# A change to a kernel

A Trainium2 kernel in Tile for eight cores. Each change is traced through the code before it is run; then its result is given, and at the end why.

## The inputs

From the reference program:

~~~python
kernel_name = 'mk_decoder_preln_d1_seqx_r4_38d478'
~~~

The reference program's inputs, by name, type and shape, before any split over the cores:

~~~text
x: bfloat16 [4, 512, 512]
ctx_1024: bfloat16 [4, 512, 256]
L0_attn_W_DKV_w: bfloat16 [128, 512]
L0_attn_W_DKV_b: bfloat16 [128]
L0_attn_W_UK_w: bfloat16 [2048, 128]
L0_attn_W_UK_b: bfloat16 [2048]
L0_attn_W_UV_w: bfloat16 [2048, 128]
L0_attn_W_UV_b: bfloat16 [2048]
L0_attn_W_KR_w: bfloat16 [64, 128]
L0_attn_W_KR_b: bfloat16 [64]
L0_attn_W_DQ_w: bfloat16 [384, 512]
L0_attn_W_DQ_b: bfloat16 [384]
L0_attn_W_UQ_w: bfloat16 [2048, 384]
L0_attn_W_UQ_b: bfloat16 [2048]
L0_attn_W_QR_w: bfloat16 [64, 128]
L0_attn_W_QR_b: bfloat16 [64]
L0_attn_W_O_w: bfloat16 [512, 2048]
L0_attn_W_O_b: bfloat16 [512]
L0_xattn_Wq: bfloat16 [128, 256]
L0_xattn_bq: bfloat16 [128]
L0_xattn_Wk: bfloat16 [128, 256]
L0_xattn_bk: bfloat16 [128]
L0_ffn_router_w: bfloat16 [8, 512]
L0_ffn_wg: bfloat16 [8, 512, 352]
L0_ffn_wu: bfloat16 [8, 512, 352]
L0_ffn_wd: bfloat16 [8, 352, 512]
L0_ffn_sg: bfloat16 [512, 704]
L0_ffn_su: bfloat16 [512, 704]
L0_ffn_sd: bfloat16 [704, 512]
~~~

## The kernel

This version passes the check below. Lines that stand in the diff are not repeated here, as marked.

~~~python
import concourse.bass as bass
import concourse.tile as tile
from concourse import mybir
F32 = mybir.dt.float32
BF = mybir.dt.bfloat16
F16 = mybir.dt.float16
F32R = mybir.dt.float32r
ALU = mybir.AluOpType
ACT = mybir.ActivationFunctionType
AX = mybir.AxisListType
ALL8 = ("core_a", "core_b", "hbm")
BATCH = ("core_a", "core_b")
NH = 16
E, H = 8, 352
HS = 704
def input_shard_spec():
    return {
        "x": (BATCH, None, None),
        "ctx_1024": (BATCH, None, None),
        "L0_attn_W_UV_w": (ALL8, None),
        "L0_attn_W_UV_b": (ALL8,),
        "L0_attn_W_O_w": (None, ALL8),
    }
def kernel(tc, ins, outs):
    nc = tc.nc
    out = outs[0]
    I = {k.replace("L0_attn_", "").replace("L0_xattn_", "x").replace("L0_ffn_", "f"): v for k, v in ins.items()}
    from contextlib import ExitStack
    with ExitStack() as es:
        es.enter_context(nc.allow_non_contiguous_dma(reason="small bias columns"))
        sb = es.enter_context(tc.sbuf_pool(name="sb", bufs=1))
        wk = es.enter_context(tc.sbuf_pool(name="wk", bufs=2))
        ps = es.enter_context(tc.psum_pool(name="ps", bufs=2))
        off_pe = nc.tensor.snap((nc.tensor.partition_id() % 2) * 256)
        half_pl = nc.gpsimd.snap(nc.gpsimd.partition_id() % 2)
        wuq = sb.tile([128, NH, 384], BF, name="wuq", tag="wq")
        wuk = sb.tile([128, NH, 128], BF, name="wuk", tag="wuk")
        wuv = sb.tile([128, 2, 128], BF, name="wuv")
        wo = sb.tile([128, 4, 256], BF, name="wo")
        bq = sb.tile([128, NH], BF, name="bq")
        bv = sb.tile([128, 2], BF, name="bv")
        xraw = sb.tile([128, 4, 512], BF, name="xraw", tag="r4a")
# ... lines 43 to 82 stand in the diff
        su = sb.tile([128, 4, HS], BF, name="su")
        sd = sb.tile([128, 6, 512], BF, name="sd")
        nc.sync.dma_start(out=sg[:], in_=I["fsg"][:, :].rearrange("(c p) h -> p c h", p=128))
        nc.sync.dma_start(out=su[:], in_=I["fsu"][:, :].rearrange("(c p) h -> p c h", p=128))
        nc.sync.dma_start(out=sd[:, 0:5, :], in_=I["fsd"][0:640, :].rearrange("(c p) d -> p c d", p=128))
        nc.sync.dma_start(out=sd[0:64, 5, :], in_=I["fsd"][640:704, :])
        EW = 2 * 4 * H + 3 * 512
        def load_experts(w, e0, n):
            for i in range(n):
                e = e0 + i
                nc.sync.dma_start(out=w[:, i, 0:4 * H].rearrange("p (c h) -> p c h", c=4), in_=I["fwg"][e].rearrange("(c p) h -> p c h", p=128))
                nc.sync.dma_start(out=w[:, i, 4 * H:8 * H].rearrange("p (c h) -> p c h", c=4), in_=I["fwu"][e].rearrange("(c p) h -> p c h", p=128))
                nc.sync.dma_start(out=w[:, i, 8 * H:8 * H + 1024].rearrange("p (c d) -> p c d", c=2), in_=I["fwd"][e, 0:256, :].rearrange("(c p) d -> p c d", p=128))
                nc.sync.dma_start(out=w[0:96, i, 8 * H + 1024:], in_=I["fwd"][e, 256:352, :])
        weA = sb.tile([128, EA, EW], BF, name="weA")
        load_experts(weA, 0, EA)
        idf = sb.tile([128, 128], F32, name="idf")
        nc.gpsimd.memset(idf[:], 0.0)
        nc.gpsimd.affine_select(out=idf[:], in_=idf[:], compare_op=ALU.not_equal, fill=1.0, base=0,
                                pattern=[[-1, 128]], channel_multiplier=1)
        idb = sb.tile([128, 128], BF, name="idb")
        nc.vector.tensor_copy(idb[:], idf[:])
        idh = sb.tile([128, 128], F16, name="idh")
        nc.vector.tensor_copy(idh[:], idf[:])
        ones = sb.tile([128, 128], F16, name="ones")
        nc.gpsimd.memset(ones[:], 1.0)
        nhalf = sb.tile([128, 4], F32, name="nhalf")
        nc.gpsimd.memset(nhalf[:], -0.5)
        def p_s():
            return ps.tile([128, 2, 512], F32, name="p_s", tag="s", bufs=2)
        def p_a():
            return ps.tile([128, 512], F32, name="p_a", tag="a", bufs=2)
        def p_t(dt):
            return ps.tile([128, 1024], dt, name="p_t", tag="t", bufs=2)
        mm = nc.tensor.matmul
        G8 = [list(range(8))]
        def ln_stats(srcs, name):
            nt = len(srcs)
            mv = sb.tile([128, nt, 2], F32, name=name + "_mv")
            ve = sb.tile([128, nt], F32, name=name + "_ve")
            rs = sb.tile([128, nt], F32, name=name + "_rs")
            for t, src in enumerate(srcs):
                st = wk.tile([128, 6], F32, name="bnst", bufs=4)
                nc.vector.bn_stats(out=st[:], in_=src)
                nc.vector.bn_aggr(out=mv[:, t, :], in_=st[:])
# ... lines 128 to 196 stand in the diff
            if h % 2 == 0:
                nc.vector.tensor_copy(A[:, h, :], p[:, 0:384])
# ... lines 199 to 318 stand in the diff
                if 0 <= i - 3 < NH:
# ... lines 320 to 325 stand in the diff
                    st_norm(i - 1)
                if 0 <= i - 3 < NH:
# ... lines 328 to 387 stand in the diff
            for c in range(4):
                mm(p[:, 0:8], lhsT=x2T[:, c, t * 128:(t + 1) * 128], rhs=rwT[:, c, :], start=(c == 0), stop=(c == 3))
            nm = wk.tile([128, 1], F32, name="nm")
            nc.vector.tensor_reduce(out=nm[:], in_=p[:, 0:8], axis=AX.X, op=ALU.max, negate=True)
            ex = wk.tile([128, 8], F32, name="ex")
            sm = wk.tile([128, 1], F32, name="sm")
            nc.scalar.activation(ex[:], p[:, 0:8], ACT.Exp, bias=nm[:], accum_out=sm[:])
            rsm = wk.tile([128, 1], F32, name="rsm")
            nc.vector.reciprocal(rsm[:], sm[:])
            gs = wk.tile([128, 8], F32, name="gs")
            nc.vector.tensor_scalar_mul(gs[:], ex[:], rsm[:])
            top = wk.tile([128, 8], F32, name="top")
            nc.vector.max(out=top[:], in_=gs[:])
            mk = wk.tile([128, 8], F32, name="mk")
            dm = wk.tile([128, 1], F32, name="dm")
            nc.vector.scalar_tensor_tensor(out=mk[:], in0=gs[:], scalar=top[:, 1:2], in1=gs[:], op0=ALU.is_ge, op1=ALU.mult, accum_out=dm[:])
            dm2 = wk.tile([128, 1], F32, name="dm2")
            nc.vector.tensor_scalar_add(dm2[:], dm[:], 1e-20)
            rdm = wk.tile([128, 1], F32, name="rdm")
            nc.vector.reciprocal(rdm[:], dm2[:])
            nc.vector.tensor_scalar_mul(gate[:, t, :], mk[:], rdm[:])
        def ffn_half(wgt, wut, nh, tag):
            chunks = [(o, min(128, nh - o)) for o in range(0, nh, 128)]
            act = wk.tile([128, len(chunks), 256], BF, name="act", tag="act", bufs=2)
            for j, (o, n) in enumerate(chunks):
                p = p_a()
                for i, w in enumerate((wgt, wut)):
                    for c in range(4):
                        mm(p[0:n, i * 256:(i + 1) * 256], lhsT=w[:, c, o:o + n], rhs=x2T[:, c, :], start=(c == 0), stop=(c == 3))
                sl = wk.tile([128, 256], BF, name="sl", bufs=3)
                nc.scalar.activation(sl[0:n, :], p[0:n, 0:256], ACT.Silu)
                nc.vector.tensor_tensor(out=act[0:n, j, :], in0=p[0:n, 256:512], in1=sl[0:n, :], op=ALU.mult)
            return act, chunks
        acc = x2
        a, chunks = ffn_half(sg, su, HS, "sh")
        p = p_s()
        for t in range(2):
            for j, (o, n) in enumerate(chunks):
                mm(p[:, t, :], lhsT=a[0:n, j, t * 128:(t + 1) * 128], rhs=sd[0:n, j, :], start=(j == 0), stop=(j == len(chunks) - 1))
            nc.vector.tensor_tensor(out=acc[:, t, :], in0=p[:, t, :], in1=acc[:, t, :], op=ALU.add)
        res = sb.tile([128, 2, 512], BF, name="res", tag="r4a")
        for e in range(E):
            wge, wue, wde = ew(e)
            a, chunks = ffn_half(wge, wue, H, "ex")
            p = p_s()
            for t in range(2):
                for j, (o, n) in enumerate(chunks):
                    mm(p[:, t, :], lhsT=a[0:n, j, t * 128:(t + 1) * 128], rhs=wde[0:n, j, :], start=(j == 0), stop=(j == len(chunks) - 1))
                dst = res if e == E - 1 else acc
                nc.vector.scalar_tensor_tensor(out=dst[:, t, :], in0=p[:, t, :], scalar=gate[:, t, e:e + 1], in1=acc[:, t, :], op0=ALU.mult, op1=ALU.add)
        every = sb.tile([128, 8, 1024], BF, name="every", tag="allB")
        with tc.collective(replica_groups=G8, shared_outs=[every[:]], sems=1) as cc:
            (s,) = cc.sems
            cc.remote_dma_broadcast_einops(every[:], res[:].rearrange("p t d -> p (t d)"), remote_sem=s, repeat="R p f -> S p R f")
            cc.wait_inc(s, 16, acquire=[every[:]])
        nc.sync.dma_start(out=out[:, :, :].rearrange("b (h t p) d -> p (b h) t d", h=2, t=2),
                          in_=every[:].rearrange("p r (t d) -> p r t d", t=2))
~~~

## The check

Each version is built for the chip and then run in the instruction-level simulator with its race detector on. The run must end, and the outputs must be finite and agree with the reference within bounds. A version can fail by a data race, a semaphore race, a deadlock, NaN or inf, wrong values, a read of memory that it has not written, or a refusal by the build. The simulator fills memory that was never written with NaN and refuses most reads of bytes that still belong to an earlier tile. Tile gives a tile its slot at its first write; tiles of one tag take their slots in the order in which the code first writes them, while other ready work may be reordered; a deadlock over slots is found when the kernel is built. The race detector takes semaphore waits and drains, with what follows from them, as order. Queue order serves between TensorE's matmuls and transposes, except in the row-tile case below; on another engine it does not order a compute instruction's write after an earlier compute instruction's read, whatever the distance. It also counts as data races, when nothing orders them, two engines on one PSUM bank and 32-partition quadrant, reads included; two matmuls from different row tiles of one tiling mode into one bank and quadrant; and two Pool instructions in which different Q7 cores both read or both write the same 16 partitions, the cores being counted from each operand's start partition. A wait on an engine's compute instruction covers its earlier compute instructions. Most reads of SBUF or PSUM bytes last written under another tensor's name are refused, padding included.

## Change 1, to the kernel above

~~~diff
--- before.py
+++ after.py
@@ -43,40 +43,38 @@
         ctx = sb.tile([128, 4, 256], BF, name="ctx", tag="ctx")
         wdkv = sb.tile([128, 512], BF, name="wdkv")
         wdq = sb.tile([128, 3, 512], BF, name="wdq", tag="wdq")
-        bdkv = sb.tile([128, 1], BF, name="bdkv")
-        bdq = sb.tile([128, 3], BF, name="bdq")
+        xbb = sb.tile([128, 2], BF, name="xbb")
         bo = sb.tile([128, 512], BF, name="bo")
         xwq = sb.tile([128, 256], BF, name="xwq")
         xwk = sb.tile([128, 256], BF, name="xwk")
-        xbq = sb.tile([128, 1], BF, name="xbq")
-        xbk = sb.tile([128, 1], BF, name="xbk")
         rw = sb.tile([8, 512], BF, name="rw")
         def pcol(v):
             return v[:].rearrange("(c p) -> p c", p=128)
         UQ = I["W_UQ_w"][:, :].rearrange("(h p) c -> p h c", p=128)
         UK = I["W_UK_w"][:, :].rearrange("(h p) c -> p h c", p=128)
         X = I["x"][0, :, :].rearrange("(t p) d -> p t d", p=128)
+        bcol = sb.tile([128, 8], F32, name="bcol")
         nc.sync.dma_start(out=xraw[:, 0:2], in_=X[:, 0:2])
         nc.scalar.dma_start(out=xraw[:, 2:4], in_=X[:, 2:4])
+        nc.gpsimd.dma_start(out=bcol[:, 0:1], in_=pcol(I["W_DKV_b"]))
+        nc.gpsimd.dma_start(out=bcol[:, 1:4], in_=pcol(I["W_DQ_b"]))
         nc.sync.dma_start(out=wdkv[:], in_=I["W_DKV_w"][:, :])
         nc.scalar.dma_start(out=wdq[:], in_=I["W_DQ_w"][:, :].rearrange("(c p) d -> p c d", p=128))
         nc.sync.dma_start(out=wuk[:], in_=UK)
-        nc.scalar.dma_start(out=wuq[:, 0:4], in_=UQ[:, 0:4])
+        nc.scalar.dma_start(out=bq[:], in_=pcol(I["W_UQ_b"]))
+        nc.sync.dma_start(out=wuq[:, 0:4], in_=UQ[:, 0:4])
+        nc.sync.dma_start(out=wo[:], in_=I["W_O_w"][:, :].rearrange("(c p) d -> p c d", p=128))
+        nc.sync.dma_start(out=wuv[:], in_=I["W_UV_w"][:, :].rearrange("(h p) c -> p h c", p=128))
+        nc.sync.dma_start(out=bv[:], in_=pcol(I["W_UV_b"]))
         nc.sync.dma_start(out=wuq[:, 4:8], in_=UQ[:, 4:8])
-        nc.sync.dma_start(out=bdkv[:], in_=pcol(I["W_DKV_b"]))
-        nc.sync.dma_start(out=bdq[:], in_=pcol(I["W_DQ_b"]))
-        nc.sync.dma_start(out=bq[:], in_=pcol(I["W_UQ_b"]))
         nc.sync.dma_start(out=wuq[:, 8:12], in_=UQ[:, 8:12])
         nc.sync.dma_start(out=wuq[:, 12:16], in_=UQ[:, 12:16])
+        nc.sync.dma_start(out=bo[:], in_=I["W_O_b"][:].partition_broadcast(128))
         nc.sync.dma_start(out=ctx[:], in_=I["ctx_1024"][0, :, :].rearrange("(t p) d -> p t d", p=128))
         nc.sync.dma_start(out=xwq[:], in_=I["xWq"][:, :])
         nc.sync.dma_start(out=xwk[:], in_=I["xWk"][:, :])
-        nc.sync.dma_start(out=xbq[:], in_=pcol(I["xbq"]))
-        nc.sync.dma_start(out=xbk[:], in_=pcol(I["xbk"]))
-        nc.sync.dma_start(out=wo[:], in_=I["W_O_w"][:, :].rearrange("(c p) d -> p c d", p=128))
-        nc.sync.dma_start(out=wuv[:], in_=I["W_UV_w"][:, :].rearrange("(h p) c -> p h c", p=128))
-        nc.sync.dma_start(out=bv[:], in_=pcol(I["W_UV_b"]))
-        nc.sync.dma_start(out=bo[:], in_=I["W_O_b"][:].partition_broadcast(128))
+        nc.sync.dma_start(out=xbb[:, 0:1], in_=pcol(I["xbq"]))
+        nc.sync.dma_start(out=xbb[:, 1:2], in_=pcol(I["xbk"]))
         nc.sync.dma_start(out=rw[:], in_=I["frouter_w"][:, :])
         EA = 5
         sg = sb.tile([128, 4, HS], BF, name="sg")
@@ -128,69 +126,67 @@
             nc.vector.tensor_scalar_add(ve[:], mv[:, :, 1], 1e-5)
             nc.gpsimd.tensor_tensor(out=rs[:], in0=ve[:], in1=nhalf[:, 0:nt], op=ALU.pow)
             return mv, rs
+        ET = mybir.EngineType
+        tiles = {}
         wdkvT = sb.tile([128, 4, 128], F32R, name="wdkvT", tag="wdkvT")
-        pt = p_t(BF)
-        for c in range(4):
-            nc.tensor.transpose(pt[:, c * 128:(c + 1) * 128], wdkv[:, c * 128:(c + 1) * 128], idb[:])
-        nc.scalar.copy(wdkvT[:].rearrange("p c k -> p (c k)"), pt[:, 0:512])
         wdqT = sb.tile([128, 4, 384], F32R, name="wdqT", tag="wdqT")
-        for cc2 in range(2):
+        xT = sb.tile([128, 4, 512], F32R, name="xT", tag="xT")
+        cqT = sb.tile([128, 3, 256], F32R, name="cqT")
+        ckvT = sb.tile([128, 512], F32R, name="ckvT")
+        ckv = sb.tile([128, 4, 128], F16, name="ckv")
+        A = sb.tile([128, NH, 384], F32R, name="A", tag="bigA")
+        qbs = sb.tile([128, NH], F32, name="qbs")
+        scale = 1.0 / (128.0 ** 0.5)
+        def st_wdkvT():
+            pt = p_t(BF)
+            for c in range(4):
+                nc.tensor.transpose(pt[:, c * 128:(c + 1) * 128], wdkv[:, c * 128:(c + 1) * 128], idb[:])
+            nc.scalar.copy(wdkvT[:].rearrange("p c k -> p (c k)"), pt[:, 0:512])
+        def st_wdqT(g):
             pt = p_t(BF)
             for k in range(2):
                 for j in range(3):
-                    c = cc2 * 2 + k
+                    c = g * 2 + k
                     nc.tensor.transpose(pt[:, (k * 3 + j) * 128:(k * 3 + j + 1) * 128], wdq[:, j, c * 128:(c + 1) * 128], idb[:])
-            nc.scalar.copy(wdqT[:, cc2 * 2:cc2 * 2 + 2, :].rearrange("p c k -> p (c k)"), pt[:, 0:768])
-        xT = sb.tile([128, 4, 512], F32R, name="xT", tag="xT")
-        for g in range(2):
-            mv, rs = ln_stats([xraw[:, 2 * g + k, :] for k in range(2)], f"l1{g}")
-            mrs = sb.tile([128, 2], F32, name=f"l1_mrs{g}")
-            nc.vector.scalar_tensor_tensor(out=mrs[:], in0=mv[:, :, 0], scalar=-1.0, in1=rs[:], op0=ALU.mult, op1=ALU.mult)
-            for k in range(2):
-                t = 2 * g + k
-                xn = sb.tile([128, 512], F32, name=f"l1_n{t}", tag=f"xn{t}")
-                if k == 0:
-                    nc.vector.tensor_scalar(out=xn[:], in0=xraw[:, t, :], scalar1=mv[:, k, 0:1], scalar2=rs[:, k:k + 1],
-                                            op0=ALU.subtract, op1=ALU.mult)
-                else:
-                    nc.scalar.activation(xn[:], xraw[:, t, :], ACT.Identity, bias=mrs[:, k:k + 1], scale=rs[:, k:k + 1])
-                p = p_a()
-                for c in range(4):
-                    nc.tensor.transpose(p[:, c * 128:(c + 1) * 128], xn[:, c * 128:(c + 1) * 128], idf[:])
-                dst, srcp = xT[:, :, t * 128:(t + 1) * 128], p[:].rearrange("p (c q) -> p c q", c=4)
-                if k == 0:
-                    nc.vector.tensor_copy(dst, srcp)
-                else:
-                    nc.scalar.copy(dst, srcp)
-        bcol = sb.tile([128, 8], F32, name="bcol")
-        nc.gpsimd.tensor_copy(bcol[:, 0:1], bdkv[:])
-        nc.gpsimd.tensor_copy(bcol[:, 1:4], bdq[:])
-        nc.gpsimd.tensor_copy(bcol[:, 4:5], xbq[:])
-        nc.gpsimd.tensor_copy(bcol[:, 5:6], xbk[:])
-        cqT = sb.tile([128, 3, 256], F32R, name="cqT")
-        for j in range(3):
+            nc.scalar.copy(wdqT[:, g * 2:g * 2 + 2, :].rearrange("p c k -> p (c k)"), pt[:, 0:768])
+        def st_xn(t, mv, rs, mrs):
+            xn = sb.tile([128, 512], F32, name=f"l1_n{t}", tag=f"xn{t}")
+            if t % 2 == 0:
+                nc.vector.tensor_scalar(out=xn[:], in0=xraw[:, t, :], scalar1=mv[:, t, 0:1], scalar2=rs[:, t:t + 1],
+                                        op0=ALU.subtract, op1=ALU.mult)
+            else:
+                nc.scalar.activation(xn[:], xraw[:, t, :], ACT.Identity, bias=mrs[:, t:t + 1], scale=rs[:, t:t + 1])
+            return xn
+        def st_xT(t, xn):
+            p = ps.tile([128, 512], F32, name="p_x", tag=("a" if t % 2 == 0 else "s"), bufs=2)
+            for c in range(4):
+                nc.tensor.transpose(p[:, c * 128:(c + 1) * 128], xn[:, c * 128:(c + 1) * 128], idf[:])
+            dst, srcp = xT[:, :, t * 128:(t + 1) * 128], p[:].rearrange("p (c q) -> p c q", c=4)
+            if t % 2 == 0:
+                nc.vector.tensor_copy(dst, srcp)
+            else:
+                nc.scalar.copy(dst, srcp)
+        def st_cq(j):
             p = p_a()
             for c in range(4):
                 mm(p[:, 0:256], lhsT=wdqT[:, c, j * 128:(j + 1) * 128], rhs=xT[:, c, bass.ds(off_pe, 256)], start=(c == 0), stop=(c == 3))
             nc.scalar.activation(cqT[:, j, :], p[:, 0:256], ACT.Identity, bias=bcol[:, 1 + j:2 + j])
-        ckvT = sb.tile([128, 512], F32R, name="ckvT")
-        p = p_a()
-        for c in range(4):
-            mm(p[:], lhsT=wdkvT[:, c, :], rhs=xT[:, c, :], start=(c == 0), stop=(c == 3))
-        nc.scalar.activation(ckvT[:], p[:], ACT.Identity, bias=bcol[:, 0:1])
-        ckv = sb.tile([128, 4, 128], F16, name="ckv")
-        p = p_a()
-        for t in range(4):
-            nc.tensor.transpose(p[:, t * 128:(t + 1) * 128], ckvT[:, t * 128:(t + 1) * 128].bitcast(F32), idf[:])
-        nc.vector.tensor_copy(ckv[:].rearrange("p t k -> p (t k)"), p[:])
-        A = sb.tile([128, NH, 384], F32R, name="A", tag="bigA")
-        scale = 1.0 / (128.0 ** 0.5)
-        qbs = sb.tile([128, NH], F32, name="qbs")
-        p = p_a()
-        for h in range(NH):
-            mm(p[:, h:h + 1], lhsT=wuk[:, h, :], rhs=bq[:, h:h + 1], start=True, stop=True)
-        nc.vector.tensor_scalar_mul(qbs[:], p[:, 0:NH], scale)
-        for h in range(NH):
+        def st_ckv():
+            p = ps.tile([128, 512], F32, name="p_x", tag="s", bufs=2)
+            for c in range(4):
+                mm(p[:], lhsT=wdkvT[:, c, :], rhs=xT[:, c, :], start=(c == 0), stop=(c == 3))
+            nc.vector.tensor_scalar_add(ckvT[:], p[:], bcol[:, 0:1])
+        def st_ckvn():
+            p = ps.tile([128, 512], F32, name="p_x", tag="s", bufs=2)
+            for t in range(4):
+                nc.tensor.transpose(p[:, t * 128:(t + 1) * 128], ckvT[:, t * 128:(t + 1) * 128].bitcast(F32), idf[:])
+            nc.scalar.copy(ckv[:].rearrange("p t k -> p (t k)"), p[:])
+        def st_qb():
+            p = p_a()
+            for h in range(NH):
+                mm(p[:, h:h + 1], lhsT=wuk[:, h, :], rhs=bq[:, h:h + 1], start=True, stop=True)
+            nc.vector.tensor_scalar_mul(qbs[:], p[:, 0:NH], scale)
+        def st_a(h):
             p = p_a()
             for c in range(3):
                 mm(p[:, c * 128:(c + 1) * 128], lhsT=wuq[:, h, c * 128:(c + 1) * 128], rhs=wuk[:, h, :], start=True, stop=True)
@@ -199,120 +195,188 @@
             else:
                 nc.scalar.copy(A[:, h, :], p[:, 0:384])
         ctxT = sb.tile([128, 2, 512], BF, name="ctxT", tag="ctxT")
-        pt = p_t(BF)
-        for c in range(2):
-            for t in range(4):
-                nc.tensor.transpose(pt[:, c * 512 + t * 128:c * 512 + (t + 1) * 128], ctx[:, t, c * 128:(c + 1) * 128], idb[:])
-        nc.scalar.copy(ctxT[:].rearrange("p c t -> p (c t)"), pt[:])
         xwT = sb.tile([128, 4, 128], BF, name="xwT")
-        pt = p_t(BF)
-        for i, w in enumerate((xwq, xwk)):
+        xqk = sb.tile([128, 2, 512], F32R, name="xqk")
+        attT = sb.tile([128, 4, 512], F16, name="attT")
+        def st_ctxT():
+            nc.vector.tensor_copy(bcol[:, 4:6], xbb[:])
+            pt = p_t(BF)
             for c in range(2):
-                nc.tensor.transpose(pt[:, (i * 2 + c) * 128:(i * 2 + c + 1) * 128], w[:, c * 128:(c + 1) * 128], idb[:])
-        nc.scalar.copy(xwT[:].rearrange("p c t -> p (c t)"), pt[:, 0:512])
-        xqk = sb.tile([128, 2, 512], F32R, name="xqk")
-        for i in range(2):
+                for t in range(4):
+                    nc.tensor.transpose(pt[:, c * 512 + t * 128:c * 512 + (t + 1) * 128], ctx[:, t, c * 128:(c + 1) * 128], idb[:])
+            nc.vector.tensor_copy(ctxT[:].rearrange("p c t -> p (c t)"), pt[:])
+            pt = p_t(BF)
+            for i, w in enumerate((xwq, xwk)):
+                for c in range(2):
+                    nc.tensor.transpose(pt[:, (i * 2 + c) * 128:(i * 2 + c + 1) * 128], w[:, c * 128:(c + 1) * 128], idb[:])
+            nc.scalar.copy(xwT[:].rearrange("p c t -> p (c t)"), pt[:, 0:512])
+        def st_xqk(i):
             p = p_a()
             for c in range(2):
                 mm(p[:], lhsT=xwT[:, i * 2 + c, :], rhs=ctxT[:, c, :], start=(c == 0), stop=(c == 1))
             nc.scalar.activation(xqk[:, i, :], p[:], ACT.Identity, bias=bcol[:, 4 + i:5 + i])
-        attT = sb.tile([128, 4, 512], F16, name="attT")
-        for g in range(2):
+        def st_xs(g):
             p = p_s()
-            att = wk.tile([128, 2, 512], F16, name="att", tag="P", bufs=5)
             for k in range(2):
                 m = g * 2 + k
                 mm(p[:, k, :], lhsT=xqk[:, 0, m * 128:(m + 1) * 128], rhs=xqk[:, 1, :], start=True, stop=True)
-            nmx = wk.tile([128, 2], F32, name="nmx", bufs=4)
-            nc.vector.tensor_reduce(out=nmx[:], in_=p[:], axis=AX.X, op=ALU.max, negate=True)
-            den = wk.tile([128, 2], F32, name="den", bufs=4)
+            tiles["xs", g] = p
+        def st_xt(g):
+            P, _ = tiles.pop(("P", 100 + g))
             pt = p_t(F16)
-            for k in range(2):
-                nc.scalar.activation(att[:, k, :], p[:, k, :], ACT.Exp, bias=nmx[:, k:k + 1], accum_out=den[:, k:k + 1])
-                rden = wk.tile([128, 1], F32, name="rden", bufs=4)
-                nc.vector.reciprocal(rden[:], den[:, k:k + 1])
-                nc.gpsimd.tensor_scalar(out=att[:, k, :], in0=att[:, k, :], scalar1=rden[:], scalar2=1.0, op0=ALU.mult, op1=ALU.mult)
             for n in range(4):
                 for k in range(2):
-                    nc.tensor.transpose(pt[:, n * 256 + k * 128:n * 256 + (k + 1) * 128], att[:, k, n * 128:(n + 1) * 128], idh[:])
+                    nc.tensor.transpose(pt[:, n * 256 + k * 128:n * 256 + (k + 1) * 128], P[:, k, n * 128:(n + 1) * 128], idh[:])
             nc.vector.tensor_copy(attT[:, :, g * 256:(g + 1) * 256], pt[:].rearrange("p (n q) -> p n q", n=4))
         payB = sb.tile([128, 2 * 512 + 8], F16, name="payB")
         allB = sb.tile([128, 8, 2 * 512 + 8], F16, name="allB", tag="allB")
-        pt = p_t(BF)
-        for h in range(2):
-            for c in range(4):
-                nc.tensor.transpose(pt[:, h * 512 + c * 128:h * 512 + (c + 1) * 128], wo[:, c, h * 128:(h + 1) * 128], idb[:])
-        woT = sb.tile([128, 2, 512], BF, name="woT", tag="ctxT")
-        nc.scalar.copy(woT[:].rearrange("p h o -> p (h o)"), pt[:])
-        for h in range(2):
+        woT = sb.tile([128, 2, 512], BF, name="woT", tag="ctx2")
+        def st_woT():
+            pt = p_t(BF)
+            for h in range(2):
+                for c in range(4):
+                    nc.tensor.transpose(pt[:, h * 512 + c * 128:h * 512 + (c + 1) * 128], wo[:, c, h * 128:(h + 1) * 128], idb[:])
+            nc.vector.tensor_copy(woT[:].rearrange("p h o -> p (h o)"), pt[:])
+        def st_B(h):
             p = p_a()
             mm(p[:], lhsT=wuv[:, h, :], rhs=woT[:, h, :], start=True, stop=True)
-            nc.vector.tensor_copy(payB[:, h * 512:(h + 1) * 512], p[:])
-        p = p_a()
-        for c in range(4):
-            for h in range(2):
-                mm(p[:, c:c + 1], lhsT=woT[:, h, c * 128:(c + 1) * 128], rhs=bv[:, h:h + 1], start=(h == 0), stop=(h == 1))
-        nc.vector.tensor_copy(payB[:, 1024:1028], p[:, 0:4])
-        nc.vector.tensor_tensor(out=payB[:, 1028:1032], in0=p[:, 0:4], in1=payB[:, 1024:1028], op=ALU.subtract)
-        with tc.collective(replica_groups=G8, shared_outs=[allB[:]], sems=1) as cc:
-            (sB,) = cc.sems
-            cc.remote_dma_broadcast_einops(allB[:], payB[:], remote_sem=sB, repeat="R p f -> S p R f")
-            cc.wait_inc(sB, 16, acquire=[allB[:]])
+            if h == 0:
+                nc.scalar.copy(payB[:, h * 512:(h + 1) * 512], p[:])
+            else:
+                nc.vector.tensor_copy(payB[:, h * 512:(h + 1) * 512], p[:])
+        def st_Bb():
+            p = p_a()
+            for c in range(4):
+                for h in range(2):
+                    mm(p[:, c:c + 1], lhsT=woT[:, h, c * 128:(c + 1) * 128], rhs=bv[:, h:h + 1], start=(h == 0), stop=(h == 1))
+            nc.vector.tensor_copy(payB[:, 1024:1028], p[:, 0:4])
+            nc.vector.tensor_tensor(out=payB[:, 1028:1032], in0=p[:, 0:4], in1=payB[:, 1024:1028], op=ALU.subtract)
+        def st_Bsend():
+            with tc.collective(replica_groups=G8, shared_outs=[allB[:]], sems=1) as cc:
+                (sB,) = cc.sems
+                cc.remote_dma_broadcast_einops(allB[:], payB[:], remote_sem=sB, repeat="R p f -> S p R f")
+                cc.wait_inc(sB, 16, acquire=[allB[:]])
+        obd = sb.tile([128, 2, 4, 128], F16, name="obd", tag="ctx")
+        def st_obd():
+            obs = sb.tile([128, 4], F32, name="obs")
+            obp = sb.tile([128, 8, 4], F32, name="obp")
+            nc.gpsimd.tensor_tensor(out=obp[:], in0=allB[:, :, 1024:1028], in1=allB[:, :, 1028:1032], op=ALU.add)
+            nc.vector.tensor_reduce(out=obs[:], in_=obp[:].rearrange("p r c -> p c r"), axis=AX.X, op=ALU.add)
+            obh = sb.tile([128, 4], F16, name="obh")
+            obl = sb.tile([128, 4], F32, name="obl")
+            obhf = sb.tile([128, 4], F32, name="obhf")
+            nc.vector.tensor_copy(obh[:], obs[:])
+            nc.vector.tensor_sub(obl[:], obs[:], obh[:])
+            nc.vector.tensor_copy(obhf[:], obh[:])
+            for c in range(4):
+                nc.gpsimd.tensor_scalar(out=obd[:, 0, c, :], in0=idh[:], scalar1=obhf[:, c:c + 1], scalar2=1.0, op0=ALU.mult, op1=ALU.mult)
+                nc.gpsimd.tensor_scalar(out=obd[:, 1, c, :], in0=idh[:], scalar1=obl[:, c:c + 1], scalar2=1.0, op0=ALU.mult, op1=ALU.mult)
         xbs = []
-        for t in range(2):
+        def st_xb(t):
             xb = sb.tile([128, 512], F32, name=f"xb{t}", tag=f"xn{2 + t}")
             nc.gpsimd.tensor_tensor(out=xb[:], in0=xraw[:, bass.ds(half_pl * 2 + t, 1), :].rearrange("p a d -> p (a d)"), in1=bo[:], op=ALU.add)
             xbs.append(xb)
         UT = sb.tile([128, NH, 256], F16, name="UT", tag="wq")
-        Sps, Ps, PTs, Tps, qTs = {}, {}, {}, {}, {}
         def st_q(h):
             p = p_a()
             for c in range(3):
                 mm(p[:, 0:256], lhsT=A[:, h, c * 128:(c + 1) * 128], rhs=cqT[:, c, :], start=(c == 0), stop=(c == 2))
             qT = wk.tile([128, 256], F32R, name="qT", bufs=3)
             nc.scalar.activation(qT[:], p[:, 0:256], ACT.Identity, bias=qbs[:, h:h + 1], scale=scale)
-            qTs[h] = qT
+            tiles["q", h] = qT
         def st_s(h):
             p = p_s()
-            qT = qTs.pop(h)
+            qT = tiles.pop(("q", h))
             for t in range(2):
                 mm(p[:, t, :], lhsT=qT[:, t * 128:(t + 1) * 128], rhs=ckvT[:], start=True, stop=True)
-            Sps[h] = p
+            tiles["xs", h - 100] = p
         def st_soft(h):
-            p = Sps.pop(h)
+            p = tiles.pop(("xs", h - 100))
             nmx = wk.tile([128, 2], F32, name="nmx", bufs=4)
             nc.vector.tensor_reduce(out=nmx[:], in_=p[:], axis=AX.X, op=ALU.max, negate=True)
             P = wk.tile([128, 2, 512], F16, name="P", bufs=5)
             den = wk.tile([128, 2], F32, name="den", bufs=4)
             for t in range(2):
                 nc.scalar.activation(P[:, t, :], p[:, t, :], ACT.Exp, bias=nmx[:, t:t + 1], accum_out=den[:, t:t + 1])
-            Ps[h] = (P, den)
+            tiles["P", h] = (P, den)
         def st_norm(h):
-            P, den = Ps[h]
+            P, den = tiles["P", h]
             rden = wk.tile([128, 2], F32, name="rden", bufs=4)
             nc.vector.reciprocal(rden[:], den[:])
             for t in range(2):
                 nc.gpsimd.tensor_scalar(out=P[:, t, :], in0=P[:, t, :], scalar1=rden[:, t:t + 1], scalar2=1.0, op0=ALU.mult, op1=ALU.mult)
         def st_t(h):
-            P, _ = Ps.pop(h)
+            P, _ = tiles.pop(("P", h))
             pt = p_t(F16)
             for n in range(4):
                 for t in range(2):
                     nc.tensor.transpose(pt[:, n * 256 + t * 128:n * 256 + (t + 1) * 128], P[:, t, n * 128:(n + 1) * 128], idh[:])
-            Tps[h] = pt
+            tiles["T", h] = pt
         def st_ev(h):
             PT = wk.tile([128, 4, 256], F16, name="PT", bufs=3)
-            nc.vector.tensor_copy(PT[:].rearrange("p n q -> p (n q)"), Tps.pop(h)[:])
-            PTs[h] = PT
+            nc.vector.tensor_copy(PT[:].rearrange("p n q -> p (n q)"), tiles.pop(("T", h))[:])
+            tiles["PT", h] = PT
         def st_u(h):
-            PT = PTs.pop(h)
+            PT = tiles.pop(("PT", h))
             p = p_a()
             for n in range(4):
                 mm(p[:, 0:256], lhsT=ckv[:, n, :], rhs=PT[:, n, :], start=(n == 0), stop=(n == 3))
             nc.scalar.copy(UT[:, h, :], p[:, 0:256])
-        ET = mybir.EngineType
+        rwT = sb.tile([128, 4, 8], BF, name="rwT")
+        def st_rwT():
+            pt = p_t(BF)
+            for c in range(4):
+                nc.tensor.transpose(pt[:, c * 8:(c + 1) * 8], rw[:, c * 128:(c + 1) * 128], idb[0:8, 0:8])
+            nc.scalar.copy(rwT[:].rearrange("p c e -> p (c e)"), pt[:, 0:32])
+        x1 = sb.tile([128, 2, 512], F32, name="x1", tag="wdqT")
+        x2 = sb.tile([128, 2, 512], F32, name="x2", tag="xT")
+        x1T = sb.tile([128, 4, 256], F16, name="x1T", tag="wdq")
+        x2T = sb.tile([128, 4, 256], F16, name="x2T", tag="wdkvT")
+        x2n = [None, None]
+        pO = {}
+        def st_o(t, h0, h1):
+            if h0 == 0:
+                if t == 0:
+                    pO[0] = p_s()
+                for k in range(2):
+                    mm(pO[0][:, t, :], lhsT=ones[:], rhs=obd[:, k].rearrange("p c q -> p (c q)"), start=(k == 0), stop=False)
+            for h in range(h0, h1):
+                r, hl = h // 2, h % 2
+                mm(pO[0][:, t, :], lhsT=UT[:, h, t * 128:(t + 1) * 128], rhs=allB[:, r, hl * 512:(hl + 1) * 512], start=False, stop=(h == NH - 1))
+            if h1 == NH:
+                nc.vector.tensor_tensor(out=x1[:, t, :], in0=pO[0][:, t, :], in1=xbs[t][:], op=ALU.add)
+        def ln_transpose(src, t, xnT, tag):
+            mv, rs = ln_stats([src], f"{tag}_{t}")
+            xn = sb.tile([128, 512], F16, name=f"{tag}_n{t}", tag=f"xn{t}")
+            nc.vector.tensor_scalar(out=xn[:], in0=src, scalar1=mv[:, 0, 0:1], scalar2=rs[:, 0:1], op0=ALU.subtract, op1=ALU.mult)
+            pt = p_t(F16)
+            for c in range(4):
+                nc.tensor.transpose(pt[:, c * 128:(c + 1) * 128], xn[:, c * 128:(c + 1) * 128], idh[:])
+            nc.scalar.copy(xnT[:, :, t * 128:(t + 1) * 128], pt[:, 0:512].rearrange("p (c q) -> p c q", c=4))
+            return xn
+        def st_apply(t):
+            p = p_a()
+            for n in range(4):
+                mm(p[:], lhsT=x1T[:, n, t * 128:(t + 1) * 128], rhs=attT[:, n, :], start=(n == 0), stop=(n == 3))
+            nc.vector.tensor_tensor(out=x2[:, t, :], in0=p[:], in1=x1[:, t, :], op=ALU.add)
         with tc.manual_schedule(engines={ET.PE, ET.DVE, ET.Activation, ET.Pool}):
+            mv, rs = ln_stats([xraw[:, t, :] for t in range(4)], "l1")
+            mrs = sb.tile([128, 4], F32, name="l1_mrs")
+            nc.vector.scalar_tensor_tensor(out=mrs[:], in0=mv[:, :, 0], scalar=-1.0, in1=rs[:], op0=ALU.mult, op1=ALU.mult)
+            st_wdkvT()
+            st_wdqT(0)
+            st_wdqT(1)
+            xn = [st_xn(t, mv, rs, mrs) for t in range(4)]
+            for t in range(4):
+                st_xT(t, xn[t])
+            st_ckv()
+            for j in range(3):
+                st_cq(j)
+            st_qb()
+            st_a(0)
             st_q(0)
+            st_a(1)
+            st_ckvn()
             for i in range(NH + 4):
                 if i < NH:
                     st_s(i)
@@ -320,6 +384,8 @@
                     st_t(i - 3)
                 if i + 1 < NH:
                     st_q(i + 1)
+                if i + 2 < NH:
+                    st_a(i + 2)
                 if i < NH:
                     st_soft(i)
                 if 0 <= i - 1 < NH:
@@ -328,60 +394,54 @@
                     st_ev(i - 3)
                 if 0 <= i - 4 < NH:
                     st_u(i - 4)
+                if i == 0:
+                    st_woT()
+                if i == 1:
+                    st_B(0)
+                    st_B(1)
+                    st_Bb()
+                if i == 2:
+                    st_Bsend()
+                if i == 9:
+                    st_xb(0)
+                if i == 10:
+                    st_xb(1)
+                if i == 12:
+                    st_obd()
+                if i == 14:
+                    st_rwT()
+                    st_ctxT()
+                if i == 15:
+                    st_xqk(0)
+                    st_xqk(1)
+                if i == 16:
+                    st_xs(0)
+                    st_soft(100)
+                    st_o(0, 0, 6)
+                if i == 17:
+                    st_xs(1)
+                    st_soft(101)
+                    st_norm(100)
+                    st_o(0, 6, 12)
+                if i == 18:
+                    st_norm(101)
+                    st_o(1, 0, 6)
+                    st_xt(0)
+                if i == 19:
+                    st_o(1, 6, 12)
+                    st_xt(1)
+            st_o(0, 12, 16)
+            st_o(1, 12, 16)
+            for t in range(2):
+                ln_transpose(x1[:, t, :], t, x1T, "l2")
+                st_apply(t)
+                x2n[t] = ln_transpose(x2[:, t, :], t, x2T, "l3")
         weB = sb.tile([128, E - EA, EW], BF, name="weB", tag="bigA")
         load_experts(weB, EA, E - EA)
         def ew(e):
             w, i = (weA, e) if e < EA else (weB, e - EA)
             return (w[:, i, 0:4 * H].rearrange("p (c h) -> p c h", c=4), w[:, i, 4 * H:8 * H].rearrange("p (c h) -> p c h", c=4),
                     w[:, i, 8 * H:].rearrange("p (c d) -> p c d", c=3))
-        obs = sb.tile([128, 4], F32, name="obs")
-        obp = sb.tile([128, 8, 4], F32, name="obp")
-        nc.vector.tensor_tensor(out=obp[:], in0=allB[:, :, 1024:1028], in1=allB[:, :, 1028:1032], op=ALU.add)
-        nc.vector.tensor_reduce(out=obs[:], in_=obp[:].rearrange("p r c -> p c r"), axis=AX.X, op=ALU.add)
-        obd = sb.tile([128, 2, 4, 128], F16, name="obd", tag="ctx")
-        obh = sb.tile([128, 4], F16, name="obh")
-        obl = sb.tile([128, 4], F32, name="obl")
-        nc.vector.tensor_copy(obh[:], obs[:])
-        nc.vector.tensor_sub(obl[:], obs[:], obh[:])
-        obhf = sb.tile([128, 4], F32, name="obhf")
-        nc.vector.tensor_copy(obhf[:], obh[:])
-        for c in range(4):
-            nc.vector.tensor_scalar_mul(obd[:, 0, c, :], idh[:], obhf[:, c:c + 1])
-            nc.vector.tensor_scalar_mul(obd[:, 1, c, :], idh[:], obl[:, c:c + 1])
-        def ln_transpose(src, t, xnT, tag):
-            mv, rs = ln_stats([src], f"{tag}_{t}")
-            xn = sb.tile([128, 512], F16, name=f"{tag}_n{t}", tag=f"xn{t}")
-            nc.vector.tensor_scalar(out=xn[:], in0=src, scalar1=mv[:, 0, 0:1], scalar2=rs[:, 0:1], op0=ALU.subtract, op1=ALU.mult)
-            pt = p_t(F16)
-            for c in range(4):
-                nc.tensor.transpose(pt[:, c * 128:(c + 1) * 128], xn[:, c * 128:(c + 1) * 128], idh[:])
-            nc.scalar.copy(xnT[:, :, t * 128:(t + 1) * 128], pt[:, 0:512].rearrange("p (c q) -> p c q", c=4))
-            return xn
-        x1 = sb.tile([128, 2, 512], F32, name="x1", tag="wdqT")
-        x2 = sb.tile([128, 2, 512], F32, name="x2", tag="xT")
-        x1T = sb.tile([128, 4, 256], F16, name="x1T", tag="wdq")
-        x2T = sb.tile([128, 4, 256], F16, name="x2T", tag="wdkvT")
-        rwT = sb.tile([128, 4, 8], BF, name="rwT")
-        pt = p_t(BF)
-        for c in range(4):
-            nc.tensor.transpose(pt[:, c * 8:(c + 1) * 8], rw[:, c * 128:(c + 1) * 128], idb[0:8, 0:8])
-        nc.vector.tensor_copy(rwT[:].rearrange("p c e -> p (c e)"), pt[:, 0:32])
-        for t in range(2):
-            p = p_a()
-            for k in range(2):
-                mm(p[:], lhsT=ones[:], rhs=obd[:, k].rearrange("p c q -> p (c q)"), start=(k == 0), stop=False)
-            for h in range(NH):
-                r, hl = h // 2, h % 2
-                mm(p[:], lhsT=UT[:, h, t * 128:(t + 1) * 128], rhs=allB[:, r, hl * 512:(hl + 1) * 512], start=False, stop=(h == NH - 1))
-            nc.vector.tensor_tensor(out=x1[:, t, :], in0=p[:], in1=xbs[t][:], op=ALU.add)
-        x2n = []
-        for t in range(2):
-            ln_transpose(x1[:, t, :], t, x1T, "l2")
-            p = p_a()
-            for n in range(4):
-                mm(p[:], lhsT=x1T[:, n, t * 128:(t + 1) * 128], rhs=attT[:, n, :], start=(n == 0), stop=(n == 3))
-            nc.vector.tensor_tensor(out=x2[:, t, :], in0=p[:], in1=x1[:, t, :], op=ALU.add)
-            x2n.append(ln_transpose(x2[:, t, :], t, x2T, "l3"))
         gate = sb.tile([128, 2, E], F32, name="gate")
         for t in range(2):
             p = p_a()
~~~

### Trace

1. The hunks in order:
   - Loads: `bdkv`/`bdq` go, and `bcol` columns 0 to 3 are filled by `nc.gpsimd.dma_start`. `xbq`/`xbk` become `xbb`. The queue order changes.
   - Prologue: straight code becomes functions `st_wdkvT` to `st_a`. `p_x` tiles use PSUM tags "a" and "s".
   - Middle: cross-attention, `woT` (tag now "ctx2"), `payB`, the collective and `obd` (tag "ctx") become functions. Dictionaries merge into `tiles`.
   - `pO` holds one "s" slot for both output halves.
   - Schedule: everything enters `tc.manual_schedule` over PE, DVE, Activation and Pool. `st_a(i + 2)` runs inside the head loop.
   - The old tail after the loop goes.

2. Loads. `bcol` is F32, filled by the Pool queue from the bias inputs. The tiles it replaces were BF, loaded on the sync queue, so the source is probably bf16 and this DMA would cast. The Trainium skill's DMA page allows a cast only in DMAs issued from GpSimd, which this one is. Columns 4:6 come from `nc.vector.tensor_copy(bcol[:, 4:6], xbb[:])`, issued in `st_ctxT` before `st_xqk` reads them. Every column read has a writer under its own name.

3. PSUM space. Tag "s" has 2 slots of 2 banks, "a" 2 of 1 bank, "t" 2 of 1 bank, hence 8 banks. `p_x` is one bank and fits an "s" slot. No growth.

4. Does the key reuse in `tiles` collide? `st_s(h)` stores `("xs", h - 100)`, keys -100 to -85. `st_xs(0)` stores `("xs", 0)`, popped by `st_soft(100)`. There is no collision. `P` has 5 slots: at i=16 tiles 14, 15 and 100 are live after `st_t(13)`. Enough.

5. `pO`: allocated at i=16 after `st_soft(100)`. `st_xs(1)` at i=17 takes the other "s" slot, released by `st_soft(100)`. t=0 and t=1 lie in separate banks, so `start=(k == 0)` of one does not clear the bits of the other. `st_o(0, 0, 6)` at i=16 reads UT heads 0 to 5, written by `st_u` at i=4 to 9. That closes in program order.

6. Slots shared in SBUF: "ctx". `obd` is first written on Pool at i=12, while `ctx` is read by PE in `st_ctxT` at i=14. Does Pool, waiting there, block PE before i=14? PE at i=14 needs `st_t(11)`, whose `st_norm(11)` is on Pool at i=12 ahead of `st_obd`. `st_norm(12)` stands behind `obd`, but is first needed by `st_t(12)` at i=15, after the ctx transposes. The "t" slots are released by `st_ev(10)` and `st_ev(11)` on DVE and by the ACT copy of `rwT`, none of which follows the blocked Pool work. By itself this one does not close a cycle.

7. Slots shared in SBUF: "wq". The kept lines are `wuq = sb.tile([128, NH, 384], BF, name="wuq", tag="wq")` in pool `sb` with `bufs=1`, and `UT = sb.tile([128, NH, 256], F16, name="UT", tag="wq")`. UT therefore gets its slot only after the last read of `wuq`. That read is in `st_a(15)`: `lhsT=wuq[:, h, c * 128:(c + 1) * 128]`. Formerly all sixteen heads of A ran before the loop.
   Now `if i + 2 < NH: st_a(i + 2)` places `st_a(15)` at i=13. UT's first write is `nc.scalar.copy(UT[:, h, :], p[:, 0:256])` in `st_u(0)`, under `if 0 <= i - 4 < NH`, at i=4.

8. Can PE run ahead to i=13 while ACT waits at i=4? The order on both is pinned by `manual_schedule`. ACT at i=4 has done `st_q(5)`'s activation, `st_a(6)` (an even head, evacuated on DVE) and `st_soft(4)`'s Exps, and now waits on the UT copy.
   - PE at i=4 ends with the four matmuls of `st_u(0)` into an "a" tile. That tile stays held until the blocked ACT copy.
   - PE at i=5: `st_s(5)` has `qT(5)`, and `st_t(2)` has its P. `st_q(6)` takes the other "a" slot, freed by DVE's `A[:, 6]` copy. Its evacuation is `nc.scalar.activation(qT[:], ...)`, behind the UT copy on ACT.
   - `st_a(7)` then needs a third "a" slot. Both are held: one by `st_u(0)`, one by `st_q(6)`, and both wait for ACT.
   PE stops at `st_a(7)`, i=5, and never reaches `st_a(15)`. So `wuq` is never released and ACT never moves.

9. Is there an escape? Even with unlimited "a" slots, `st_s(6)` at i=6 needs `qT(6)` from ACT, behind the same copy. A further slot for UT is not available with `bufs=1`. The tile is released as a whole, after all its accessors, so early heads of `wuq` free nothing. The cycle is: UT copy on ACT waits for `st_a(15)` on PE, which follows `st_a(7)`, which waits for ACT.

10. Remaining places. `x1` on "wdqT", `x2` on "xT", `x1T` on "wdq" and `x2T` on "wdkvT" are written after the loop. The old readers there (`st_cq`, `st_ckv`, the transposes) all precede the loop. `weB` on "bigA" follows `st_q(15)` at i=14. `xb` on "xn2"/"xn3" is written at i=9 and 10, after the prologue. These close.
    The new Pool operands, `obp` from `allB` and `obd` from `idh`, are all in SBUF, legal for Pool. The collective at i=2 needs only `payB`, whose producers come earlier.

11. Weighing: the operand and key checks close, and the "ctx" inversion is survivable alone. The "wq" inversion is a true cycle on every schedule that keeps program order, and slot deadlocks are found at build time. The forecast is a deadlock between ACT's first UT copy and PE's later reads of `wuq`.

Verdict before the run: it deadlocks (chance of passing: 3 in 100).

### Result

The version deadlocked.

~~~text
concourse.bass_interp.DeadlockException: Deadlock detected!
Tile UT_202 (needed by I-522, InstTensorCopy from kernel.py::324) is waiting for a slot of tag 'wq' of pool 'sb' (bufs=1); all of that tag's slots are held by wuq_107.
Tile weB_1234 (needed by I-1235, InstDMACopy from kernel.py::91) is waiting for a slot of tag 'bigA' of pool 'sb' (bufs=1); all of that tag's slots are held by A_192.
Tile every_1753 (needed by I-1754, InstRemoteDMABroadcastHostgenTriggerAnt from kernel.py::499) is waiting for a slot of tag 'allB' of pool 'sb' (bufs=1); all of that tag's slots are held by allB_199.
Tile p_a_541 (needed by I-542, InstMatmult from kernel.py::192) is waiting for a slot of tag 'a' of pool 'ps' (bufs=2); all of that tag's slots are held by p_a_517, p_a_535.
If the tiles on a line above must be live at the same time, raise bufs= for their tag or give some of them another tag.
Core 0, ins I-540, InstActivation from kernel.py::285 deadlocked waiting for instruction I-522, InstTensorCopy from kernel.py::324 to start in instruction I-540
Core 0, ins I-543, InstMatmult from kernel.py::192 deadlocked waiting for instruction I-542, InstMatmult from kernel.py::192 to start in instruction I-543
Core 0, ins I-544, InstMatmult from kernel.py::192 deadlocked waiting for instruction I-543, InstMatmult from kernel.py::192 to start in instruction I-544
Core 0, ins I-545, InstTensorCopy from kernel.py::196 deadlocked waiting for instruction I-543, InstMatmult from kernel.py::192 to complete in instruction I-545
Core 0, ins I-545, InstTensorCopy from kernel.py::196 deadlocked waiting for instruction I-542, InstMatmult from kernel.py::192 to complete in instruction I-545
Core 0, ins I-545, InstTensorCopy from kernel.py::196 deadlocked waiting for instruction I-540, InstActivation from kernel.py::285 to start in instruction I-545
[cut]
~~~

## Trying a fix

Steps 7 to 9 found it: I-522 (line 324) is the UT copy awaiting `wuq_107`; I-540 (285) is the activation of `st_q(6)`, and I-542 (192) is `st_a(7)` lacking an "a" slot. The printed message is cut. UT needs 8192 bytes per partition already dead: tag "xT".

~~~diff
--- before.py
+++ after.py
@@ -277,5 +277,5 @@
             nc.gpsimd.tensor_tensor(out=xb[:], in0=xraw[:, bass.ds(half_pl * 2 + t, 1), :].rearrange("p a d -> p (a d)"), in1=bo[:], op=ALU.add)
             xbs.append(xb)
-        UT = sb.tile([128, NH, 256], F16, name="UT", tag="wq")
+        UT = sb.tile([128, NH, 256], F16, name="UT", tag="xT")
         def st_q(h):
             p = p_a()
~~~

`xT` is last read by `st_cq(2)`, before the loop, and `x2` first writes the tag in `st_apply(0)`, after the last UT matmul. Both UT and `xT` take 8192 bytes per partition, so SBUF does not grow. `A` and `weB`, and `allB` and `every`, then follow in order. The risk is a fault that the stall hid: the late `ctx` to `obd` handover, or the collective inside the manual schedule. Both appear sound. Chance of passing: 87 in 100.

The patched version passed the check.

The pass confirms that UT can use the `xT` slot and that nothing hidden by the stall fails the check: neither the `ctx` to `obd` handover nor the collective in the manual schedule. It was not run on a chip. The patch cures the fault for the check and keeps `st_a` in the loop. It ties UT's first write to the last `xT` read and `x2` to UT's last read. No other printed place needs mending.

## Why change 1 failed

The rule, from the message and the code: a one-slot tag passes on only after all accesses to its holder, so under a fixed engine order none of those accesses may depend on the tile that waits for the slot. Before the change all sixteen heads of `A` were computed ahead of the head loop. The last read of `wuq` therefore preceded UT's first write, and the shared tag "wq" was harmless.

On a chip. The build stops while the instructions are being ordered, so no program exists and nothing reaches a chip.

The trace in hindsight. Steps 7 to 9 decided it, and they hold. Step 2's "probably" can be firmer: the kernel before the change passes with the same biases loaded into BF tiles from the sync queue, and a DMA from that queue cannot cast, so the sources are bf16. The pass shows that the build takes the load into `bcol`, and its values stay within bounds. Step 6 called the `obd` handover on "ctx" survivable, and the patched version, which leaves it in place, passes.

To carry over. When work that reads a tile is moved into a loop under a fixed engine order, find the tile that next takes its one-slot tag and check that no moved read waits, through data, slots or engine order, for that tile's first write. A read that stands later in the code is not a fault by itself: the `ctx` transposes at i=14 stand after the first write of `obd` at i=12, and the patched version passes.
